# A change to a kernel

A Trainium2 kernel in raw Bass. Each change is traced through the code before it is run; then its result is given, and at the end why.

## The inputs

From the reference program:

~~~python
kernel_name = 'mk_adaln_ffn_d1_seqx_r4_86e2f0'
_drawn_inputs = setup_inputs
def setup_inputs(seed: int=0):
    np.random.seed(seed)
    _w = jnp.asarray
    def _rec_inputs():
        import jax
        import jax.numpy as jnp
        _rk = jax.random.key(seed)
        x = -7.109e-05 + 0.9999 * jax.random.normal(jax.random.fold_in(_rk, 1), (8, 256, 1024), jnp.float32)
        _lenS = 256 - jax.random.randint(jax.random.fold_in(_rk, 7), (8,), 0, max(1, 256 // 4) + 1, jnp.int32)
        _lenS2 = 256 - jax.random.randint(jax.random.fold_in(_rk, 8), (8,), 0, max(1, 256 // 4) + 1, jnp.int32)
        itok_B_0_15 = jax.random.randint(jax.random.fold_in(_rk, 11), (8,), 0, 16, jnp.int32)
        return (x, itok_B_0_15)
    x, itok_B_0_15 = _rec_inputs()
    def _L0_cond_setup():
        import jax, jax.numpy as jnp
        import numpy as np
        MAX_LORAS = 16
        IN, OUT = (1024, 1024)
        B, S = (8, 512)
        key = jax.random.key(seed)
        k1, k2, k3 = jax.random.split(key, 3)
        x = jax.random.normal(k1, (B, S, IN), dtype=jnp.float32)
        adapter_ids = jax.random.randint(k2, (B,), 0, MAX_LORAS)
        weight = jax.random.normal(k3, (MAX_LORAS, OUT, IN), dtype=jnp.float32) * 0.02
        return {'x': x, 'adapter_ids': adapter_ids, 'weight': weight}
    _L0_cond_all = _L0_cond_setup()
    _L0_cond_in = {k: v for k, v in _L0_cond_all.items() if k in ('weight',)}
    del _L0_cond_all
    def _L0_ffn_setup():
        import jax, jax.numpy as jnp
        import numpy as np
        B, L, H, Dh, M = (4, 512, 16, 64, 256)
        D = H * Dh
        key = jax.random.key(seed)
        kx, ku, kd, kp = jax.random.split(key, 4)
        x = jax.random.normal(kx, (B, L, D), dtype=jnp.float32)
        up = jax.random.normal(ku, (H, Dh, M), dtype=jnp.float32)
        down = jax.random.normal(kd, (H, M, Dh), dtype=jnp.float32)
        perm = jax.random.permutation(kp, D)
        return {'x': x, 'up': up, 'down': down, 'perm': perm}
    _L0_ffn_all = _L0_ffn_setup()
    _L0_ffn_in = {k: v for k, v in _L0_ffn_all.items() if k in ('up', 'down', 'perm')}
    del _L0_ffn_all
    return {'x': x, 'itok_B_0_15': itok_B_0_15, 'L0_cond_weight': _L0_cond_in['weight'], 'L0_ffn_up': _L0_ffn_in['up'], 'L0_ffn_down': _L0_ffn_in['down'], 'L0_ffn_perm': _L0_ffn_in['perm']}
def setup_inputs(seed=0):
    import zlib
    import numpy as np
    out = dict(_drawn_inputs(seed))
    spreads = {}
    factors = {}
    for name, (base, spread) in spreads.items():
        noise = np.random.default_rng([zlib.crc32(name.encode()), seed]).standard_normal(out[name].shape)
        drawn = base * np.exp(spread * noise) if base else spread * noise
        out[name] = jnp.asarray(drawn.astype(out[name].dtype))
    for name, factor in factors.items():
        out[name] = (out[name] * factor).astype(out[name].dtype)
    return out
~~~

## The kernel

This version passes the check below. Lines that stand in the diff are not repeated here, as marked.

~~~python
from contextlib import ExitStack
import numpy as np
import concourse.bass as bass
from concourse import mybir
F32 = mybir.dt.float32
F32R = mybir.dt.float32r
I32 = mybir.dt.int32
ALU = mybir.AluOpType
ACT = mybir.ActivationFunctionType
P = 128
B, S, D = 8, 256, 1024
NW = 16
H, DH, M = 16, 64, 256
KT = D // P
OU = 256
OT = OU // P
LPB = D // OU
BC = 2
CH = B // BC
TOK = BC * S
LU = BC * LPB
FU = H // 2
MT = M // P
HALF = KT // 2
NL = B * LPB
NF = CH * FU
FIRST = [(0, 1), (1, 3), (3, 5), (5, KT)]
PIECES = len(FIRST)
# ... lines 29 to 51 stand in the diff
        def sb(name, shape, dt):
            return ctx.enter_context(nc.sbuf_tensor(name, shape, dt))
        def pb(name, shape):
            return ctx.enter_context(nc.psum_tensor(name, shape, F32))
        def sem(name):
# ... lines 57 to 82 stand in the diff
        w_in = [sem(f"w_in{i}") for i in range(WRAW)]
        third_w_in = [sem(f"third_w_in{n}") for n in range(2)]
        x_in = sem("x_in")
        up_in = sem("up_in")
        down_in = sem("down_in")
        y_parked = [sem(f"y_parked{i}") for i in range(YS)]
        t_in = [sem(f"t_in{i}") for i in range(TG)]
        rows_in = [sem(f"rows_in{i}") for i in range(XR)]
        late_rows_in = [sem(f"late_rows_in{i}") for i in range(FU)]
        out_written = [sem(f"out_written{i}") for i in range(XR)]
        late_out_written = sem("late_out_written")
        ones_set = sem("ones_set")
        first_w_hi = [sem(f"first_w_hi{g}") for g in range(PAIR)]
        first_w_lo = [sem(f"first_w_lo{g}") for g in range(PAIR)]
        first_x_hi = sem("first_x_hi")
        first_x_lo = sem("first_x_lo")
        idx_ready = sem("idx_ready")
        w_hi_done = sem("w_hi_done")
        w_lo_done = sem("w_lo_done")
        x_hi_done = sem("x_hi_done")
        x_lo_done = sem("x_lo_done")
        up_hi_done = sem("up_hi_done")
        up_lo_done = sem("up_lo_done")
        first_half_done = sem("first_half_done")
        lora_done = sem("lora_done")
        y_summed = sem("y_summed")
# ... lines 109 to 114 stand in the diff
        block = ctx.enter_context(nc.Block(no_gpsimd_drain=True))
        def late_half(f):
# ... lines 117 to 149 stand in the diff
        def _(sp):
            def adapter_of(b):
                return sp.value_load(ids[0:1, b:b + 1], min_val=0, max_val=NW - 1)
            def w_rows(adapter, i, k):
                return w[bass.ds(adapter * LPB + i, 1), :, k, :].rearrange("a p k o -> (a p) k o")
            def load_third_w(adapter):
                for n in range(2):
                    k = slice(n * HALF, (n + 1) * HALF)
                    sp.dma_start(w_raw[:, PAIR, k, :], w_rows(adapter, PAIR, k)).then_inc(third_w_in[n], 16)
            def load_w(g, adapter):
                if WRAW <= g < WRAW + PAIR:
                    sp.wait_ge(first_w_lo[g - WRAW], PIECES)
                elif g >= WRAW + PAIR:
                    sp.wait_ge(w_lo_done, 2 * (g - WRAW - PAIR + 1))
                sp.dma_start(w_raw[:, g % WRAW, :, :], w_rows(adapter, g % LPB, slice(0, KT))).then_inc(w_in[g % WRAW], 16)
            def load_x(b):
                if b == 1:
                    sp.wait_ge(first_x_lo, PIECES)
                else:
                    sp.wait_ge(x_lo_done, b - 1)
                sp.dma_start(x_raw[:, :, :], x_cols[b, :, 0:KT, :]).then_inc(x_in, 16)
            adapter = adapter_of(0)
            def load_first_w(g, n):
                k = slice(*FIRST[n])
                sp.dma_start(w_raw[:, g, k, :], w_rows(adapter, g, k)).then_inc(first_w_in[g][n], 16)
            for n in range(PIECES):
                load_first_w(0, n)
                if n + 1 >= X_BY_ACT and n + 1 < PIECES:
                    k = slice(*FIRST[n + 1])
                    sp.dma_start(x_raw[:, k, :], x_cols[0, :, k, :]).then_inc(first_x_in[n + 1], 16)
                load_first_w(1, n)
            load_third_w(adapter)
            for g in range(PAIR + 1, NL):
                if g % LPB == 0:
                    adapter = adapter_of(g // LPB)
                load_w(g, adapter)
                if g % LPB == 3 and g // LPB + 1 < B:
                    load_x(g // LPB + 1)
                if g == UP_AFTER:
                    sp.dma_start(up_raw[:, :, :], up).then_inc(up_in, 16)
                if g == DOWN_AFTER:
                    sp.dma_start(down_sb[:, :, :, :], down).then_inc(down_in, 16)
        @block.gpsimd
        def _(pool):
            pool.dma_start(idx[:, 0, :], perm).then_inc(perm_in, 16)
# ... lines 195 to 203 stand in the diff
                chunk = f // FU
# ... lines 205 to 271 stand in the diff
                act.wait_ge(third_w_in[n], 16)
                if n == 0:
                    act.wait_ge(first_half_done, 1)
                else:
                    act.wait_ge(lora_done, OT)
                k = slice(n * HALF, (n + 1) * HALF)
                nc.scalar.activation(w_hi[:, PAIR % WS, k, :], w_raw[:, PAIR, k, :], ACT.Copy).then_inc(w_hi_done, 1)
            def w_high(g):
                act.wait_ge(w_in[g % WRAW], w_landed(g))
                act.wait_ge(lora_done, OT * (g - WS + 1))
                for n in range(2):
                    k = slice(n * HALF, (n + 1) * HALF)
                    nc.scalar.activation(w_hi[:, g % WS, k, :], w_raw[:, g % WRAW, k, :], ACT.Copy).then_inc(w_hi_done, 1)
            def x_high(b):
                act.wait_ge(x_in, 16 * b)
                if b >= XS:
                    act.wait_ge(lora_done, OT * LPB * (b - XS + 1))
                nc.scalar.activation(x_hi[:, b % XS, :, :], x_raw[:, :, :], ACT.Copy).then_inc(x_hi_done, 1)
            def up_high(n):
                f = slice(n * UP_HEADS, (n + 1) * UP_HEADS)
                act.wait_ge(up_in, 16)
                nc.scalar.activation(up_hi[:, f, :], up_raw[:, f, :], ACT.Copy).then_inc(up_hi_done, 1)
            def y_park(g):
                row = (g // LU) * D + (g % LPB) * OU
                tok = (g // LPB % BC) * S
                act.wait_ge(y_summed, OT * (g + 1))
                act.dma_start(y_rows[row:row + OU, tok:tok + S].rearrange("(o p) s -> p o s", o=OT),
                              y_out[:, g % YS, :, :]).then_inc(y_parked[g % YS], 16)
            def t_high(f):
                act.wait_ge(t_in[f % TG], 16 * (f // TG + 1))
# ... lines 302 to 315 stand in the diff
            def first_x_high(n):
                k = slice(*FIRST[n])
                act.wait_ge(first_x_in[n], 16)
                nc.scalar.activation(x_hi[:, 0, k, :], x_raw[:, k, :], ACT.Copy).then_inc(first_x_hi, 1)
            def first_w_high(g, n):
                k = slice(*FIRST[n])
                act.wait_ge(first_w_in[g][n], 16)
                nc.scalar.activation(w_hi[:, g, k, :], w_raw[:, g, k, :], ACT.Copy).then_inc(first_w_hi[g], 1)
            act.wait_ge(ones_set, 1)
            nc.scalar.activation(table[:, :], ones[:, 0:1], ACT.Gelu)
            for n in range(X_AHEAD):
                first_x_high(n)
            for n in range(PIECES):
                if n >= X_AHEAD:
                    first_x_high(n)
                for g in range(PAIR):
                    first_w_high(g, n)
# ... lines 333 to 373 stand in the diff
                k = slice(n * HALF, (n + 1) * HALF)
                dve.wait_ge(w_hi_done, 2 * (g - PAIR) + n + 1)
                nc.vector.tensor_tensor(w_lo[:, g % WS, k, :], w_raw[:, g % WRAW, k, :],
                                        w_hi[:, g % WS, k, :].bitcast(F32), ALU.subtract).then_inc(w_lo_done, 1)
            def w_low(g):
                for n in range(2):
                    w_low_half(g, n)
            def x_low(b):
                dve.wait_ge(x_hi_done, b)
                nc.vector.tensor_tensor(x_lo[:, b % XS, :, :], x_raw[:, :, :], x_hi[:, b % XS, :, :].bitcast(F32),
                                        ALU.subtract).then_inc(x_lo_done, 1)
            def up_low(n):
                f = slice(n * UP_HEADS, (n + 1) * UP_HEADS)
                dve.wait_ge(up_hi_done, n + 1)
                nc.vector.tensor_tensor(up_lo[:, f, :], up_raw[:, f, :], up_hi[:, f, :].bitcast(F32),
# ... lines 389 to 395 stand in the diff
                    dve.wait_ge(y_parked[g % YS], 16 * (g // YS))
                for o in range(OT):
# ... lines 398 to 403 stand in the diff
                else:
                    dve.wait_ge(rows_in[f % XR], 16 * (f // XR + 1))
                for n, tok in enumerate(token_parts(f)):
                    dve.wait_ge(down_done, f + n + 1)
                    last = nc.vector.tensor_tensor(row_place(f)[:, tok], down_place(f, n), row_place(f)[:, tok], ALU.add)
                last.then_inc(added, 1)
            def first_x_low(n):
                k = slice(*FIRST[n])
                dve.wait_ge(first_x_hi, n + 1)
                nc.vector.tensor_tensor(x_lo[:, 0, k, :], x_raw[:, k, :], x_hi[:, 0, k, :].bitcast(F32),
                                        ALU.subtract).then_inc(first_x_lo, 1)
            def first_w_low(g, n):
                k = slice(*FIRST[n])
                dve.wait_ge(first_w_hi[g], n + 1)
                nc.vector.tensor_tensor(w_lo[:, g, k, :], w_raw[:, g, k, :], w_hi[:, g, k, :].bitcast(F32),
                                        ALU.subtract).then_inc(first_w_lo[g], 1)
            nc.vector.memset(ones, 1.0).then_inc(ones_set, 1)
            for n in range(X_AHEAD):
                first_x_low(n)
            for n in range(PIECES):
                if n >= X_AHEAD:
                    first_x_low(n)
# ... lines 426 to 468 stand in the diff
                pe.wait_ge(ones_set, 1)
                for n in range(WARM):
                    nc.tensor.matmul(ps[3][:, 1, 0:P], ones, ones, start=True, stop=True)
            def first_lora_piece(g, n):
                ks = range(*FIRST[n])
                pe.wait_ge(first_x_lo, n + 1)
                pe.wait_ge(first_w_hi[g], n + 1)
                for o in range(OT):
                    col = slice(o * P, (o + 1) * P)
                    for k in ks:
                        nc.tensor.matmul(y_bank(g, o), w_hi[:, g, k, col], x_pair[:, 0, k, :, :], start=(k == 0), stop=False)
                pe.wait_ge(first_w_lo[g], n + 1)
                for o in range(OT):
                    col = slice(o * P, (o + 1) * P)
                    for k in ks:
                        last = nc.tensor.matmul(y_bank(g, o)[:, 0, :], w_lo[:, g, k, col], x_hi[:, 0, k, :], start=False, stop=(k == KT - 1))
                    if n == PIECES - 1:
                        last.then_inc(lora_done, 1)
                if g == 0 and n == HALF_PIECE:
                    last.then_inc(first_half_done, 1)
            def lora_unit(g):
                b, ws = g // LPB, g % WS
# ... lines 491 to 504 stand in the diff
                        if o == 0 and k % HALF == 0:
                            pe.wait_ge(w_hi_done, 2 * (g - PAIR) + k // HALF + 1)
                        nc.tensor.matmul(y_bank(g, o), w_hi[:, ws, k, col], x_pair[:, xs, k, :, :], start=(k == 0), stop=False)
                for o in range(OT):
                    col = slice(o * P, (o + 1) * P)
                    for k in range(KT):
                        if o == 0 and k % HALF == 0:
# ... lines 512 to 558 stand in the diff
                    last.then_inc(down_done, 1)
            warm()
# ... lines 561 to 588 stand in the diff
    x, w = np.asarray(x), np.asarray(L0_cond_weight)
    up, down = np.asarray(L0_ffn_up), np.asarray(L0_ffn_down)
    perm, ids = np.asarray(L0_ffn_perm), np.asarray(itok_B_0_15)
    def apart(slices):
        return np.pad(slices, ((0, 0), (0, 0), (0, APART), (0, 0)))
    arrays = {
        "x_cols": apart(x.reshape(B, S, KT, P).transpose(0, 3, 2, 1)),
        "x_rows": x.reshape(CH, BC, S, D)[:CH // 2].transpose(0, 3, 1, 2).reshape(CH // 2 * D, TOK),
        "x_late": x.reshape(CH, BC, S, D)[CH // 2:].transpose(3, 0, 1, 2).reshape(D, 2 * TOK),
        "w": apart(w.reshape(NW * LPB, OU, KT, P).transpose(0, 3, 2, 1)),
        "up": up.reshape(FU, 2, DH, M).transpose(1, 2, 0, 3).reshape(P, FU, M),
        "down": down.reshape(H, MT, P, DH).transpose(2, 0, 1, 3),
        "perm": perm.reshape(FU, P).T,
        "ids": ids.reshape(1, B),
    }
# ... lines 604 to 613 stand in the diff
~~~

## The check

Each version is built for the chip and then run in the instruction-level simulator with its race detector on. The run must end, and the outputs must be finite and agree with the reference within bounds. A version can fail by a data race, a semaphore race, a deadlock, NaN or inf, wrong values, a read of memory that it has not written, or a refusal by the build. The simulator fills memory that was never written with NaN and refuses most reads of bytes that still belong to an earlier tile.

## Change 1, to the kernel above

~~~diff
--- before.py
+++ after.py
@@ -29,23 +29,23 @@
 X_BY_ACT = 3
 X_AHEAD = 3
 HALF_PIECE = 2
-LAST_PAIR = 1
 APART = 1
 WARM = 11
 WRAW, WS, XS = 4, 2, 2
-YS, TG, SS, HS, XR = 4, 6, 2, 4, 9
-PAIR, QUAD, LEAD = 2, 4, 2
-QUADS = NL // QUAD
-PAIRS = NF // PAIR
-BLOCKS = QUADS - LEAD - 1
-TURNS = 2 * BLOCKS - 1
-UP_QUAD, UP_UNITS = 2, (0, 1)
+YS, TG, SS, HS, XR = 4, 16, 8, 8, 10
+PAIR, BANKS = 2, 4
+GROUP = 8
+GROUPS = NF // GROUP
+PARTS = GROUP * MT
+COPIED = (2, 5, 8, 11)
+GELU_PLACE = {0: 0, 1: 1, 3: 2, 4: 3, 6: 4, 7: 5, 9: 6, 10: 7, 12: 8, 2: 9, 13: 10, 5: 11, 14: 12, 15: 13, 8: 14, 11: 15}
+UP_UNITS = (16, 17)
 UP_HEADS = FU // len(UP_UNITS)
-UP_AFTER, DOWN_AFTER = 7, 9
+UP_AFTER, DOWN_AFTER = 12, 15
+UP_AT = 8
+T_FROM = 16
 LATE = NF // 2
-LATE_BLOCKS = {3: (0, 1), 4: (2, 3, 4, 5, 6, 7)}
-SPLIT_BLOCKS = (FU - 2, FU - 1)
-def build(nc, x_cols, x_rows, x_late, w, up, down, perm, ids, out_rows, out_late):
+def build(nc, x_cols, x_rows, x_late, w, up, down, perm, ids, out_rows):
     y_rows = nc.dram_tensor("y_rows", [CH * D, TOK], F32, kind="Internal").ap()
     ctx = ExitStack()
     with ctx:
@@ -57,26 +57,27 @@
             return ctx.enter_context(nc.semaphore(name))
         table = sb("table", [P, 1], F32)
         idx = sb("idx", [P, CH, FU], I32)
-        idx_late = sb("idx_late", [P, 2, FU], I32)
         w_raw = sb("w_raw", [P, WRAW, KT, OU], F32)
-        w_hi = sb("w_hi", [P, WS, KT, OU], F32R)
-        w_lo = sb("w_lo", [P, WS, KT, OU], F32R)
         x_raw = sb("x_raw", [P, KT, S], F32)
-        x_pair = sb("x_pair", [P, XS, KT, 2, S], F32R)
-        x_hi, x_lo = x_pair[:, :, :, 0, :], x_pair[:, :, :, 1, :]
         up_hi = sb("up_hi", [P, FU, M], F32R)
         up_lo = sb("up_lo", [P, FU, M], F32R)
         down_sb = sb("down_sb", [P, H, MT, DH], F32)
         y_out = sb("y_out", [P, YS, OT, S], F32)
-        t_raw = sb("t_raw", [P, TG, TOK], F32)
         t_hi = sb("t_hi", [P, SS, TOK], F32R)
-        t_lo = sb("t_lo", [P, SS, TOK], F32R)
+        rows = sb("rows", [P, XR, TOK], F32)
+        with ExitStack() as before_split:
+            t_raw = before_split.enter_context(nc.sbuf_tensor("t_raw", [P, TG, TOK], F32))
+        t_lo = sb("t_lo", [P, TG, TOK], F32R)
+        with ExitStack() as first_product:
+            x_pair = first_product.enter_context(nc.sbuf_tensor("x_pair", [P, XS, KT, 2, S], F32R))
+            w_hi = first_product.enter_context(nc.sbuf_tensor("w_hi", [P, WS, KT, OU], F32R))
+            w_lo = first_product.enter_context(nc.sbuf_tensor("w_lo", [P, WS, KT, OU], F32R))
         hidden = sb("hidden", [P, HS, MT, 2, TOK], F32)
-        rows = sb("rows", [P, XR, TOK], F32)
+        x_hi, x_lo = x_pair[:, :, :, 0, :], x_pair[:, :, :, 1, :]
         ones = rows[:, 0, 0:P]
         late_rows = w_raw.rearrange("p w k o -> p (w k o)").rearrange("p (f t) -> p f t", t=2 * TOK)
-        up_raw = hidden[:, 0, :, :, :].rearrange("p m h t -> p (m h t)").rearrange("p (f m) -> p f m", f=FU)
-        ps = [pb(f"ps{i}", [P, 2, TOK]) for i in range(4)]
+        up_raw = t_raw[:, UP_AT:UP_AT + FU * M // TOK, :].rearrange("p s t -> p (s t)").rearrange("p (f m) -> p f m", f=FU)
+        ps = [pb(f"ps{i}", [P, 2, TOK]) for i in range(BANKS)]
         perm_in = sem("perm_in")
         first_w_in = [[sem(f"first_w_in{g}_{n}") for n in range(PIECES)] for g in range(PAIR)]
         first_x_in = [sem(f"first_x_in{n}") for n in range(PIECES)]
@@ -109,6 +110,7 @@
         t_hi_done = sem("t_hi_done")
         t_lo_done = sem("t_lo_done")
         up_done = sem("up_done")
+        up_copied = sem("up_copied")
         gelu_done = sem("gelu_done")
         down_done = sem("down_done")
         added = sem("added")
@@ -117,33 +119,20 @@
             return slice(f // FU % 2 * TOK, (f // FU % 2 + 1) * TOK)
         def row_place(f):
             return late_rows[:, f % FU, late_half(f)] if f >= LATE else rows[:, f % XR, :]
-        def lora_of(q):
-            return range(QUAD * q, QUAD * (q + 1)) if q < QUADS else range(0)
-        def block_behind(q):
-            return q - LEAD if 0 <= q - LEAD < BLOCKS else None
-        def up_set(f):
-            p = f // PAIR
-            if p < TURNS:
-                return ((p + 1) // 2 + 1 - p % 2 + f) % 2
-            return (p - TURNS + BLOCKS + f) % 2
-        def units(p):
-            return range(PAIR * p, PAIR * (p + 1)) if 0 <= p < PAIRS else range(0)
-        def up_banks(f, m):
-            return ps[2 * up_set(f) + m]
-        def down_bank(f):
-            p = f // PAIR
-            if p < TURNS - 1:
-                return ps[2 * ((p // 2 + 1) % 2) + p % 2][:, f % 2, :]
-            return ps[2 * ((p + 1 - TURNS + BLOCKS) % 2)][:, f % 2, :]
         def y_bank(g, o):
-            q = g // QUAD
-            return ps[2 * ((q + g % QUAD // 2 + (q == LEAD)) % 2) + g % 2][:, o, :].rearrange("p (c s) -> p c s", c=2)
+            return ps[g % BANKS][:, o, :].rearrange("p (c s) -> p c s", c=2)
+        def up_banks(h):
+            return ps[h % BANKS]
+        def gelus_to(j, h):
+            return PARTS * j + GELU_PLACE[h] + 1
+        def copies_to(j, h):
+            return len(COPIED) * j + COPIED.index(h) + 1
         def token_parts(f):
             return (slice(0, S), slice(S, TOK)) if f == NF - 1 else (slice(0, TOK),)
         def down_place(f, n):
             if n == 1:
-                return ps[LAST_PAIR][:, 0, 0:S]
-            return down_bank(f)[:, token_parts(f)[0]]
+                return ps[0][:, 0, 0:S]
+            return ps[f % GROUP // 2][:, f % 2, :][:, token_parts(f)[0]]
         def w_landed(g):
             return 16 * (g // WRAW + (g % WRAW > PAIR))
         @block.sync
@@ -195,9 +184,7 @@
             pool.wait_ge(perm_in, 16)
             for chunk in range(1, CH):
                 nc.gpsimd.tensor_scalar(idx[:, chunk, :], idx[:, 0, :], D * chunk, None, ALU.add).then_inc(idx_ready, 1)
-            for half in range(2):
-                nc.gpsimd.tensor_scalar(idx_late[:, half, :], idx[:, 0, :], 2, half, ALU.mult, ALU.add).then_inc(idx_ready, 1)
-            pool.wait_ge(idx_ready, CH - 1 + 2)
+            pool.wait_ge(idx_ready, CH - 1)
             def rows_of(f):
                 return bass.IndirectOffsetOnAxis(ap=idx[:, f // FU, f % FU:f % FU + 1], axis=0)
             def gather_t(f):
@@ -205,67 +192,45 @@
                 if f % FU == 0:
                     for s in range(YS):
                         pool.wait_ge(y_parked[s], 16 * (LU // YS) * (chunk + 1))
+                if f == UP_AT:
+                    pool.wait_ge(up_lo_done, len(UP_UNITS))
                 if f >= TG:
-                    pool.wait_ge(t_lo_done, f - TG + 1)
+                    pool.wait_ge(up_done, MT * (f - TG + 1))
                 nc.gpsimd.indirect_dma_start(t_raw[:, f % TG, :], None, y_rows[0:D * (chunk + 1), :],
                                              rows_of(f)).then_inc(t_in[f % TG], 16)
             def gather_rows(f):
                 if f >= XR:
                     pool.wait_ge(out_written[f % XR], 16 * (f // XR))
                 nc.gpsimd.indirect_dma_start(row_place(f), None, x_rows, rows_of(f)).then_inc(rows_in[f % XR], 16)
-            def block_rows(b):
-                return bass.IndirectOffsetOnAxis(ap=idx[:, 0, b:b + 1], axis=0)
             def gather_late_rows(b):
                 g = NL - WRAW + b // 2
                 pool.wait_ge(w_lo_done, 2 * (g - PAIR + 1))
-                nc.gpsimd.indirect_dma_start(late_rows[:, b, :], None, x_late, block_rows(b)).then_inc(late_rows_in[b], 16)
+                block_rows = bass.IndirectOffsetOnAxis(ap=idx[:, 0, b:b + 1], axis=0)
+                nc.gpsimd.indirect_dma_start(late_rows[:, b, :], None, x_late, block_rows).then_inc(late_rows_in[b], 16)
             def scatter(f):
                 pool.wait_ge(added, f + 1)
-                nc.gpsimd.indirect_dma_start(out_rows, rows_of(f), row_place(f), None).then_inc(out_written[f % XR], 16)
-            def scatter_late(f):
-                if f % FU in SPLIT_BLOCKS or f >= NF - FU:
-                    pool.wait_ge(added, f + 1)
-                if f % FU in SPLIT_BLOCKS:
-                    half = bass.IndirectOffsetOnAxis(ap=idx_late[:, f // FU % 2, f % FU:f % FU + 1], axis=0)
-                    nc.gpsimd.indirect_dma_start(out_late.rearrange("d (h t) -> (d h) t", h=2), half, row_place(f),
-                                                 None).then_inc(late_out_written, 16)
-                elif f >= NF - FU:
-                    nc.gpsimd.indirect_dma_start(out_late, block_rows(f % FU), late_rows[:, f % FU, :],
-                                                 None).then_inc(late_out_written, 16)
-            def gather_t_pair(p):
-                for f in units(p):
+                written = out_written[f % XR] if f < LATE else late_out_written
+                nc.gpsimd.indirect_dma_start(out_rows, rows_of(f), row_place(f), None).then_inc(written, 16)
+            for f in range(FU):
+                gather_t(f)
+            for f in range(XR):
+                gather_rows(f)
+            for f in range(FU, TG):
+                gather_t(f)
+            for b in range(FU):
+                gather_late_rows(b)
+            for j in range(GROUPS):
+                for f in range(TG + GROUP * j, TG + GROUP * (j + 1)):
                     if f < NF:
                         gather_t(f)
-            def scatter_pair(p):
-                for f in units(p):
-                    if f < LATE:
-                        scatter(f)
-                    else:
-                        scatter_late(f)
-            gather_t_pair(0)
-            for f in range(3):
-                gather_rows(f)
-            gather_t_pair(1)
-            gather_t_pair(2)
-            for k in range(BLOCKS):
-                if k > 0:
-                    gather_t_pair(2 * k + 2)
-                    scatter_pair(2 * k - 2)
-                gather_t_pair(2 * k + 3)
-                if k > 0:
-                    scatter_pair(2 * k - 1)
-                pool.wait_ge(lora_done, OT * (QUAD * (k + LEAD + 1) + 1))
-                for f in range(4 * k + 3, 4 * k + 7):
-                    if f < LATE:
+                for f in range(GROUP * j, GROUP * (j + 1)):
+                    scatter(f)
+                if j == 0:
+                    for f in range(XR, LATE):
                         gather_rows(f)
-                for b in LATE_BLOCKS.get(k, ()):
-                    gather_late_rows(b)
-            for p in range(2 * BLOCKS + 2, PAIRS + 4):
-                gather_t_pair(p)
-                scatter_pair(p - 4)
             for s in range(XR):
                 pool.wait_ge(out_written[s], 16 * ((LATE - 1 - s) // XR + 1))
-            pool.wait_ge(late_out_written, 16 * (FU + len(SPLIT_BLOCKS)))
+            pool.wait_ge(late_out_written, 16 * (NF - LATE))
         @block.scalar
         def _(act):
             def third_w_high(n):
@@ -302,14 +267,14 @@
                 if f >= SS:
                     act.wait_ge(up_done, MT * (f - SS + 1))
                 nc.scalar.activation(t_hi[:, f % SS, :], t_raw[:, f % TG, :], ACT.Copy).then_inc(t_hi_done, 1)
-            def gelu(f):
-                if f == 0:
-                    act.wait_ge(up_lo_done, len(UP_UNITS))
-                if f >= HS:
-                    act.wait_ge(down_done, f - HS + 1)
-                for m in range(MT):
-                    act.wait_ge(up_done, MT * f + m + 1)
-                    nc.scalar.activation(hidden[:, f % HS, m, :, :], up_banks(f, m)[:, :, :], ACT.Gelu).then_inc(gelu_done, 1)
+            def gelu(j, h):
+                act.wait_ge(up_done, PARTS * j + h + 1)
+                place = hidden[:, h // MT, h % MT, :, :]
+                nc.scalar.activation(place, up_banks(h)[:, :, :], ACT.Gelu).then_inc(gelu_done, 1)
+            def gelu_in_place(j, h):
+                act.wait_ge(up_copied, copies_to(j, h))
+                place = hidden[:, h // MT, h % MT, :, :]
+                nc.scalar.activation(place, place, ACT.Gelu).then_inc(gelu_done, 1)
             for n in range(X_BY_ACT):
                 k = slice(*FIRST[n])
                 act.dma_start(x_raw[:, k, :], x_cols[0, :, k, :]).then_inc(first_x_in[n], 16)
@@ -333,41 +298,41 @@
             for n in range(2):
                 third_w_high(n)
             w_high(PAIR + 1)
-            for q in range(QUADS):
-                k = block_behind(q)
-                for g in lora_of(q):
-                    if q > LEAD and g % QUAD == 0:
-                        for f in units(2 * (q - LEAD) - 1):
-                            t_high(f)
-                    if g % QUAD == (0 if q > LEAD else 2) and q + 1 < B:
-                        x_high(q + 1)
-                    if q == LEAD and g % QUAD == 2:
-                        for f in units(0):
-                            t_high(f)
-                    if g % QUAD < 3 and PAIR <= g < NL - 2:
-                        w_high(g + 2)
-                    if q != LEAD or g % QUAD < 3:
-                        y_park(g)
-                    if q == UP_QUAD and g % QUAD in UP_UNITS:
-                        up_high(UP_UNITS.index(g % QUAD))
-                if k:
-                    for f in units(2 * k - 1):
-                        gelu(f)
-                        t_high(f + PAIR)
-                if k == 0:
-                    gelu(0)
-                    y_park(QUAD * q + 3)
-                if QUAD * q + 5 < NL:
-                    w_high(QUAD * q + 5)
-                if k is not None:
-                    for f in units(2 * k):
-                        if f > 0:
-                            gelu(f)
-            for p in range(TURNS, PAIRS):
-                for f in units(p):
-                    gelu(f)
-                    if p + 1 < PAIRS:
-                        t_high(f + PAIR)
+            for g in range(NL - 1):
+                if g % LPB == 2 and g // LPB + 1 < B:
+                    x_high(g // LPB + 1)
+                if PAIR <= g < NL - 2 and g % LPB < 3:
+                    w_high(g + 2)
+                y_park(g)
+                if PAIR <= g < NL - 2 and g % LPB == 3:
+                    w_high(g + 2)
+                if g in UP_UNITS:
+                    up_high(UP_UNITS.index(g))
+                if g >= T_FROM and g % 2 == 1:
+                    t_high((g - T_FROM) // 2)
+            t_high(GROUP - 1)
+            for j in range(GROUPS):
+                gelu(j, 0)
+                if j == 0:
+                    y_park(NL - 1)
+                gelu(j, 1)
+                gelu(j, 3)
+                gelu(j, 4)
+                gelu(j, 6)
+                gelu(j, 7)
+                gelu(j, 9)
+                gelu(j, 10)
+                gelu(j, 12)
+                gelu_in_place(j, 2)
+                gelu(j, 13)
+                gelu_in_place(j, 5)
+                gelu(j, 14)
+                gelu(j, 15)
+                gelu_in_place(j, 8)
+                gelu_in_place(j, 11)
+                if j + 1 < GROUPS:
+                    for f in range(GROUP * (j + 1), GROUP * (j + 2)):
+                        t_high(f)
         @block.vector
         def _(dve):
             def w_low_half(g, n):
@@ -389,7 +354,7 @@
                                         ALU.subtract).then_inc(up_lo_done, 1)
             def t_low(f):
                 dve.wait_ge(t_hi_done, f + 1)
-                nc.vector.tensor_tensor(t_lo[:, f % SS, :], t_raw[:, f % TG, :], t_hi[:, f % SS, :].bitcast(F32),
+                nc.vector.tensor_tensor(t_lo[:, f % TG, :], t_raw[:, f % TG, :], t_hi[:, f % SS, :].bitcast(F32),
                                         ALU.subtract).then_inc(t_lo_done, 1)
             def y_sum(g):
                 if g >= YS:
@@ -398,6 +363,9 @@
                     dve.wait_ge(lora_done, OT * g + o + 1)
                     nc.vector.tensor_reduce(y_out[:, g % YS, o, :], y_bank(g, o).rearrange("p c s -> p s c"),
                                             mybir.AxisListType.X, ALU.add).then_inc(y_summed, 1)
+            def up_copy(j, h):
+                dve.wait_ge(up_done, PARTS * j + h + 1)
+                nc.vector.tensor_copy(hidden[:, h // MT, h % MT, :, :], up_banks(h)[:, :, :]).then_inc(up_copied, 1)
             def add_x(f):
                 if f >= LATE:
                     dve.wait_ge(late_rows_in[f % FU], 16)
@@ -426,43 +394,42 @@
                 for g in range(PAIR):
                     first_w_low(g, n)
             w_low(PAIR)
-            for q in range(QUADS):
-                k = block_behind(q)
-                for g in lora_of(q):
-                    if q > LEAD and g % QUAD == 0:
-                        for f in units(2 * (q - LEAD) - 1):
-                            t_low(f)
-                    if g % QUAD == (0 if q > LEAD else 2) and q + 1 < B:
-                        x_low(q + 1)
-                    if q == LEAD and g % QUAD >= 2:
-                        n = g % QUAD - 2
-                        y_sum(g)
-                        if n == 0:
-                            for f in units(0):
-                                t_low(f)
-                        w_low_half(QUAD * (q + 1), n)
-                    else:
-                        y_sum(g)
-                        if g % QUAD < 3 and 0 < g < NL - 2:
-                            w_low(g + 2)
-                    if q == UP_QUAD and g % QUAD in UP_UNITS:
-                        up_low(UP_UNITS.index(g % QUAD))
-                if k:
-                    for i in range(PAIR):
-                        t_low(PAIR * 2 * k + i)
-                        add_x(PAIR * (2 * k - 2) + i)
-                    for f in units(2 * k - 1):
+            for g in range(NL):
+                if g % LPB == 2 and g // LPB + 1 < B:
+                    x_low(g // LPB + 1)
+                y_sum(g)
+                if 0 < g < NL - 2:
+                    w_low(g + 2)
+                if g in UP_UNITS:
+                    up_low(UP_UNITS.index(g))
+                if T_FROM <= g < NL - 1 and g % 2 == 1:
+                    t_low((g - T_FROM) // 2)
+                if g == NL - 2:
+                    t_low(GROUP - 1)
+            for j in range(GROUPS):
+                for h in COPIED:
+                    up_copy(j, h)
+                first = GROUP * j
+                if j + 1 == GROUPS:
+                    for f in range(first, NF):
                         add_x(f)
-                if QUAD * q + 5 < NL:
-                    w_low(QUAD * q + 5)
-            for p in range(TURNS, PAIRS):
-                if p + 1 < PAIRS:
-                    for f in units(p + 1):
-                        t_low(f)
-                for f in units(p - 1):
-                    add_x(f)
-            for f in units(PAIRS - 1):
-                add_x(f)
+                else:
+                    add_x(first)
+                    add_x(first + 1)
+                    add_x(first + 2)
+                    t_low(first + GROUP)
+                    add_x(first + 3)
+                    t_low(first + GROUP + 1)
+                    t_low(first + GROUP + 2)
+                    add_x(first + 4)
+                    t_low(first + GROUP + 3)
+                    t_low(first + GROUP + 4)
+                    t_low(first + GROUP + 5)
+                    add_x(first + 5)
+                    t_low(first + GROUP + 6)
+                    t_low(first + GROUP + 7)
+                    add_x(first + 6)
+                    add_x(first + 7)
         @block.tensor
         def _(pe):
             def warm():
@@ -491,14 +458,8 @@
                 xs = b % XS
                 if g % LPB == 0:
                     pe.wait_ge(x_lo_done, b)
-                q = g // QUAD
-                if q > LEAD:
-                    f = PAIR * 2 * (q - LEAD - 1) + g % QUAD // 2
-                    pe.wait_ge(gelu_done, MT * f + g % 2 + 1)
-                elif q == LEAD:
-                    pe.wait_ge(y_summed, OT * (g - QUAD + 1))
-                elif q > 0:
-                    pe.wait_ge(y_summed, OT * (g - 1 if g % QUAD < 2 else g - 5))
+                if g >= BANKS:
+                    pe.wait_ge(y_summed, OT * (g - BANKS + 1))
                 for o in range(OT):
                     col = slice(o * P, (o + 1) * P)
                     for k in range(KT):
@@ -512,47 +473,48 @@
                             pe.wait_ge(w_lo_done, 2 * (g - PAIR) + k // HALF + 1)
                         last = nc.tensor.matmul(y_bank(g, o)[:, 0, :], w_lo[:, ws, k, col], x_hi[:, xs, k, :], start=False, stop=(k == KT - 1))
                     last.then_inc(lora_done, 1)
+            def up_banks_free(j, h):
+                if h in COPIED:
+                    pe.wait_ge(up_copied, copies_to(j, h))
+                else:
+                    pe.wait_ge(gelu_done, gelus_to(j, h))
             def up_unit(f):
-                p, ts = f // PAIR, f % SS
-                behind_quad = p == 0 or p % 2 == 1 and p <= TURNS
-                q = (p + 1) // 2 + LEAD
+                j, ts = f // GROUP, f % SS
                 if f == 0:
                     pe.wait_ge(up_lo_done, len(UP_UNITS))
-                if behind_quad:
-                    pe.wait_ge(y_summed, OT * (QUAD * q + 2 * (f % 2 + 1)))
-                elif f % 2 == 1:
-                    pe.wait_ge(added, f - 1 if p < TURNS else f - 3)
                 pe.wait_ge(t_lo_done, f + 1)
                 for m in range(MT):
                     col = slice(m * P, (m + 1) * P)
-                    if not behind_quad and f % 2 == 0:
-                        pe.wait_ge(gelu_done, MT * (f - 1) + m + 1)
-                    if not behind_quad and f % 2 == 1 and p > TURNS:
-                        pe.wait_ge(gelu_done, MT * (f - 3) + m + 1)
-                    acc = up_banks(f, m)
-                    for h in range(2):
-                        own = slice(h * DH, (h + 1) * DH)
-                        nc.tensor.matmul(acc[:, h, :], up_hi[own, f % FU, col], t_hi[own, ts, :], start=True, stop=False)
-                    for h in range(2):
-                        own = slice(h * DH, (h + 1) * DH)
-                        nc.tensor.matmul(acc[:, h, :], up_hi[own, f % FU, col], t_lo[own, ts, :], start=False, stop=False)
-                    for h in range(2):
-                        own = slice(h * DH, (h + 1) * DH)
-                        last = nc.tensor.matmul(acc[:, h, :], up_lo[own, f % FU, col], t_hi[own, ts, :], start=False, stop=True)
+                    h = MT * (f % GROUP) + m
+                    if h >= BANKS:
+                        up_banks_free(j, h - BANKS)
+                    elif j == 0:
+                        pe.wait_ge(y_summed, OT * (NL - BANKS + h + 1))
+                    else:
+                        pe.wait_ge(added, GROUP * (j - 1) + 2 * (h + 1))
+                    acc = up_banks(h)
+                    for i in range(2):
+                        own = slice(i * DH, (i + 1) * DH)
+                        nc.tensor.matmul(acc[:, i, :], up_hi[own, f % FU, col], t_hi[own, ts, :], start=True, stop=False)
+                    for i in range(2):
+                        own = slice(i * DH, (i + 1) * DH)
+                        nc.tensor.matmul(acc[:, i, :], up_hi[own, f % FU, col], t_lo[own, f % TG, :], start=False, stop=False)
+                    for i in range(2):
+                        own = slice(i * DH, (i + 1) * DH)
+                        last = nc.tensor.matmul(acc[:, i, :], up_lo[own, f % FU, col], t_hi[own, ts, :], start=False, stop=True)
                     last.then_inc(up_done, 1)
             def down_unit(f):
+                j, i = f // GROUP, f % GROUP
                 if f == 0:
                     pe.wait_ge(down_in, 16)
-                p = f // PAIR
-                if f % PAIR == 0:
-                    if p < TURNS - 1:
-                        pe.wait_ge(gelu_done, MT * PAIR * (p // 2 * 2 + 1) + p % 2 + 1)
-                    else:
-                        pe.wait_ge(gelu_done, MT * PAIR * (p + 1) + 1 if p + 1 < PAIRS else MT * NF)
+                if i % 2 == 0:
+                    up_banks_free(j, PARTS - BANKS + i // 2)
                 for n, tok in enumerate(token_parts(f)):
+                    if n == 1:
+                        pe.wait_ge(added, GROUP * j + 1)
                     acc = down_place(f, n)
                     for m in range(MT):
-                        pe.wait_ge(gelu_done, MT * f + m + 1)
+                        pe.wait_ge(gelu_done, gelus_to(j, MT * i + m))
                         for h in range(2):
                             last = nc.tensor.matmul(acc[h * DH:(h + 1) * DH, :], down_sb[:, 2 * (f % FU) + h, m, :],
                                                     hidden[:, f % HS, m, h, tok], start=(m == 0), stop=(m == MT - 1))
@@ -561,28 +523,13 @@
             for n in range(PIECES):
                 for g in range(PAIR):
                     first_lora_piece(g, n)
-            for q in range(QUADS):
-                k = block_behind(q)
-                for g in lora_of(q):
-                    if g >= PAIR:
-                        lora_unit(g)
-                if k:
-                    for f in units(2 * k - 1):
-                        up_unit(f)
-                    for f in units(2 * k - 2):
-                        down_unit(f)
-                    for f in units(2 * k - 1):
-                        down_unit(f)
-                if k is not None:
-                    for f in units(2 * k):
-                        up_unit(f)
-            for p in range(TURNS, PAIRS):
-                for f in units(p):
+            for g in range(PAIR, NL):
+                lora_unit(g)
+            for j in range(GROUPS):
+                for f in range(GROUP * j, GROUP * (j + 1)):
                     up_unit(f)
-                for f in units(p - 1):
+                for f in range(GROUP * j, GROUP * (j + 1)):
                     down_unit(f)
-            for f in units(PAIRS - 1):
-                down_unit(f)
 def kernel(x, itok_B_0_15, L0_cond_weight, L0_ffn_up, L0_ffn_down, L0_ffn_perm):
     import concourse.bacc as bacc
     from concourse.bass_utils import run_bass_kernel_spmd
@@ -604,10 +551,8 @@
     arrays = {n: np.ascontiguousarray(a) for n, a in arrays.items()}
     nc = bacc.Bacc("TRN2", target_bir_lowering=False, num_devices=1)
     aps = [nc.dram_tensor(n, a.shape, mybir.dt.from_np(a.dtype), kind="ExternalInput").ap() for n, a in arrays.items()]
-    out_rows = nc.dram_tensor("out_rows", [CH // 2 * D, TOK], F32, kind="ExternalOutput").ap()
-    out_late = nc.dram_tensor("out_late", [D, 2 * TOK], F32, kind="ExternalOutput").ap()
-    build(nc, *aps, out_rows, out_late)
+    out_rows = nc.dram_tensor("out_rows", [CH * D, TOK], F32, kind="ExternalOutput").ap()
+    build(nc, *aps, out_rows)
     got = run_bass_kernel_spmd(nc, [arrays], core_ids=[0]).results[0]
-    rows = got["out_rows"].reshape(CH // 2, D, BC, S).transpose(0, 2, 3, 1)
-    late = got["out_late"].reshape(D, CH // 2, BC, S).transpose(1, 2, 3, 0)
-    return np.ascontiguousarray(np.concatenate([rows, late])).reshape(B, S, D)
+    rows = got["out_rows"].reshape(CH, D, BC, S).transpose(0, 2, 3, 1)
+    return np.ascontiguousarray(rows).reshape(B, S, D)
~~~

### Trace

1. The diff, in order.
 - Constants: TG=16, SS=8, HS=8, XR=10, BANKS=4, GROUP=8. With NF=32 and NL=32, GROUPS=4 and PARTS=16.
 - Allocations: `t_lo` follows the closed `t_raw`, and `hidden` follows the closed `x_pair`, `w_hi`, `w_lo`. `up_raw` moves to `t_raw` slots 8..11.
 - Helpers: new PSUM maps over `ps[0..3]`. New semaphore `up_copied`.
 - Pool: new waits and order, and all scatters go to `out_rows`.
 - Scalar: new order, with `gelu_in_place`.
 - Vector: new order, with `up_copy`; `t_low` writes `t_lo[:, f % TG]`.
 - Tensor: new bank waits, ups and downs in groups of eight.
 - Host: one output tensor.

2. Space, in bytes per partition: `w_raw` 32768, `x_raw` 8192, `up_hi`+`up_lo` 16384, `down_sb` 8192, `y_out` 8192, `t_hi` 16384, `rows` 20480, `t_lo` 32768, `hidden` 65536. The sum is 208896, plus under 1 KiB for `table` and `idx`. The Trainium skill's SBUF page gives about 208 KiB usable, 212992. The same sum for the old kernel is 210944, so the new one is smaller. PSUM is 4 × 4 KiB, the full 16 KiB as before.

3. Does `hidden` overwrite live first-product data? `x_pair` is 32768 bytes, `w_hi` and `w_lo` 16384 each, exactly the 65536 of `hidden`. Its first writers are `gelu(0, 0)` and `up_copy(0, 2)`, behind `up_done` 1 and 3. The skill's TensorE page has MATMULs complete in program order, so `up_done` 1 follows every lora matmul; those waited for the x and w splits. Readers and writers of the old bytes are finished.

4. Does `t_lo` over `t_raw` lose data? Both are 16 slots of 2048 bytes, and `t_low(f)` goes slot `f % 16` onto itself, elementwise. ACT's read precedes it through `t_hi_done`. The next gather into the slot waits `up_done, MT * (f - TG + 1)`: f=16 waits 2, f=31 waits 32, so PE has read `t_lo`. `t_hi[f % 8]` is rewritten after `up_done` 2*(f-7), and PE's wait on `t_lo_done` covers DVE's read.

5. Can `up_raw` be hit by gathers? It fills 8*256/512 = 4 slots, 8..11. `gather_t(8)` waits `up_lo_done` 2, and `up_low` waited `up_hi_done`; later gathers issue after that wait. The SP load at g=12 finds slots nothing has used. Closed.

6. First-product cycle check. `lora_unit(g)` waits `y_summed, OT * (g - 3)`, so `ps[g % 4]` was summed for g-4. ACT at g=2 runs `x_high(1)`, `w_high(4)` (lora 2 done), `y_park(2)`; DVE runs `x_low(1)`, `y_sum(2)`, `w_low(4)`. At g=6, `x_high(2)` waits `lora_done` 8, met by loras 0..3, and its load needs `w_lo_done` 4, `w_low(3)`, done at DVE g=1. At g=29 the last `w_high(31)` and `w_low(31)` run. `w_low(2)` stands before the loop and `w_low(3)` at g=1, so nothing is skipped.

7. Are `t_high` and `t_low` paired? ACT does odd g: 17→0, 29→6, then `t_high(7)` after `y_park(30)`. DVE does 17→0, 29→6, and `t_low(7)` at g=30 after `y_sum(30)`, on which `y_park(30)` depends. `y_sum(31)` needs `y_parked[3]` 112, from `y_park(27)`. These gathers need only chunk 0, `y_parked` 32. No cycle. `y_park(31)` after `gelu(0, 0)` is fine: chunk 3 is wanted first at f=24.

8. Group banks. For j=0, h=0..3 wait `y_summed` 58, 60, 62, 64, matching lora 28..31 in `ps[0..3]`. For h≥4 the wait is on h-4: 6 waits copy 2, 15 waits copy 11, the rest a gelu. ACT's order 0,1,3,4,6,7,9,10,12,2,13,5,14,15,8,11 equals `GELU_PLACE`. A possible stall: gelu 12 needs up 12, which needs copy 8, which DVE makes without ACT. The in-place gelus come after their copies. No cycle.

9. Down products: i=0 uses `ps[0]` after gelu 12, i=2 `ps[1]` after 13, i=4 `ps[2]` after 14, i=6 `ps[3]` after 15. Each matmul also waits its own `gelus_to`. f=31's second part enters `ps[0][:, 0]` after `added` 25, block 24's add. Next-group ups wait `added` 8(j-1)+2(h+1): j=1, h=0 waits 2, h=3 waits 8, the two downs in that tensor. DVE reading one half while PE writes the other touches another bank. `hidden` is refilled only after the next group's `up_done`, later than the downs on PE.

10. DVE between groups: `t_low(8)` follows three adds; PE issues all eight downs before `up_unit(8)`, so adds need no `t_low`. `t_high(8)` waits `up_done` 2 and gather 8. Could ACT stall on t 16..23? Those are gathered in pool j=0, waiting `up_done` 2 to 16. 24..31 come in pool j=1, waiting up to 32; ups 8..15 need no scatter of that turn.

11. Rows: slots 0..9 are filled first. `rows[0]` holds `ones`, but the chunk-0 `y_parked` wait follows the warm matmuls. `gather_rows(10..15)` wait `out_written[0..5]` 16 after scatters 0..7. Final waits: slots 0..5 at 32, 6..9 at 16, late 16*16 = 256 for sixteen scatters. `gather_late_rows(b)` waits `w_lo_done` for g=28+b//2, the last user of `w_raw` slot b//2.

12. Values: late half 0 is chunk 2, half 1 chunk 3, as `x_late` is laid out. `rows_of(f)` adds 1024*chunk, and `out_rows` has 4*1024 rows, which the host transposes per chunk. Removing `idx_late` leaves three increments, matching `CH - 1`. `up_copy` is a VectorE read of PSUM into SBUF with one input and equal shapes [128, 2, 512], which is legal. Gpsimd touches no PSUM.

13. The riskiest new access is `gelu(0, h)` and `up_copy` writing over the first product's operands, closed by `up_done` on an in-order PE; next is `gather_t(f)` over `t_lo`, closed by its `up_done` wait. No open race, cycle or value fault remains, so the forecast is a pass, with residual doubt about tensors addressed after their allocation closes.

Verdict before the run: it passes the check (chance of passing: 85 in 100).

### Result

The version passed the check. It also gave the right result on a Trainium2 chip.

## Why change 1 passed

A near version failed with a data race:

~~~text
PsumBankConflict: PSUM bank conflict (core 0): PE WRITE(ps0) and the earlier DVE READ(ps0) both use PSUM bank 0, partitions 0-31, and nothing orders them: the earlier instruction is DVE instruction #219 and engine PE is only synchronized with DVE instructions through #218.
Prior Instruction I-1768 : DVE TensorTensor wait:S[down_done]>=25 out=[dt.float32@w_raw_set+512:[[8192, 128], [1, 512]]] in=[dt.float32@ps0_set:[[1024, 128], [1, 512]], dt.float32@w_raw_set+512:[[8192, 128], [1, 512]]] op=AluOpType.add  update:S[added]++1
[cut]
~~~

From that version to this one:

~~~diff
--- before.py
+++ after.py
@@ -511,4 +511,6 @@
                     up_banks_free(j, PARTS - BANKS + i // 2)
                 for n, tok in enumerate(token_parts(f)):
+                    if n == 1:
+                        pe.wait_ge(added, GROUP * j + 1)
                     acc = down_place(f, n)
                     for m in range(MT):
~~~

The easiest place to break is the last block's second half. `token_parts(f)` splits only f=31, and `down_place(f, 1)` is `ps[0][:, 0, 0:S]`. That bank already holds block 24's down product: 24 % 8 // 2 = 0 and 24 % 2 = 0.

Its reader is `add_x(24)` on Vector, which waits `down_done, f + n + 1` = 25. The message shows this instruction: wait 25, in-place operand `w_raw_set+512`, which is late row 0 in its second half.

PE's other waits do not cover that read. `up_banks_free(j, PARTS - BANKS + i // 2)` waits for gelu 12 to 15 in this group, and the gelu waits concern `hidden`. In the last group `add_x(24)` comes straight after the four `up_copy` calls. PE waits for the fourth copy before part 15 of the group, in `up_unit(31)`, and its knowledge of Vector ends there: counted from the code, that copy is Vector's 218th instruction, and the message says #218, with the add at #219.

The near version lacks `pe.wait_ge(added, GROUP * j + 1)`. With j=3 the wait is for 25, the count after `add_x(24)`. That add needs nothing from block 31, so the wait closes no cycle.

The rule is in the message and in the Trainium skill's PSUM page: two engines in one bank and quadrant must be ordered. That page calls a collision a hardware error; the near version on a chip is not run.

The trace in hindsight. One clause is false: step 8 says that besides parts 6 and 15 "the rest" wait a gelu, but 5 and 8 are in `COPIED` too, so part 9 waits copy 5 and part 12 waits copy 8, as the same step's later words on part 12 have it. The slip hides no fault. Step 9 decided it: "f=31's second part enters `ps[0][:, 0]` after `added` 25, block 24's add". Recounted, 8 × 3 + 1 = 25. Step 13 ranked the overlaid operands as riskier, but the near run's break was at the place step 9 had closed.

Steps 2 to 4 rested on unprinted allocator behaviour, that space from a closed inner scope is reused and `t_lo` lies slot for slot on `t_raw`. The simulator pass and the right result on the chip are consistent with this and settle the stated doubt about addressing tensors after their allocation closes for this kernel; the addresses themselves are not printed.

To carry over. When a rescheduled kernel puts one extra partial result into a PSUM bank outside its regular rotation, find that bank's last reader on another engine and check that the writer is ordered after it, for example by a wait on that reader's own count or on that of a later compute instruction of its engine; waits made for other banks may stop short of it.
